# A change to a kernel

A Trainium2 kernel in raw Bass. Each change is traced through the code before it is run; then its result is given, and at the end why.

## The inputs

The reference program's inputs, by name, type and shape:

~~~text
x: float32 [3125, 256]
src: int32 [103125]
dst: int32 [103125]
edge_attr_8: float32 [103125, 8]
edge_weight: float32 [103125]
L0_gnn_Wq: float32 [256, 256]
L0_gnn_Wk: float32 [256, 256]
L0_gnn_Wv: float32 [256, 256]
L0_gnn_Wo: float32 [256, 256]
L0_ffn_router_w1: float32 [256, 128]
L0_ffn_router_b1: float32 [128]
L0_ffn_router_w2: float32 [128, 6]
L0_ffn_router_b2: float32 [6]
L0_ffn_expert_w1: float32 [6, 256, 256]
L0_ffn_expert_b1: float32 [6, 256]
L0_ffn_expert_w2: float32 [6, 256, 256]
L0_ffn_expert_b2: float32 [6, 256]
L0_ffn_expert_w3: float32 [6, 256, 256]
L0_ffn_expert_b3: float32 [6, 256]
L1_gnn_weight: float32 [256, 256]
L1_gnn_attn_l: float32 [4, 64]
L1_gnn_attn_r: float32 [4, 64]
L1_ffn_Wr: float32 [256, 8]
L1_ffn_br: float32 [8]
L1_ffn_W1: float32 [8, 256, 256]
L1_ffn_b1: float32 [8, 256]
L1_ffn_g1: float32 [8, 256]
L1_ffn_be1: float32 [8, 256]
L1_ffn_m1: float32 [8, 256]
L1_ffn_v1: float32 [8, 256]
L1_ffn_W2: float32 [8, 256, 256]
L1_ffn_b2: float32 [8, 256]
L1_ffn_g2: float32 [8, 256]
L1_ffn_be2: float32 [8, 256]
L1_ffn_m2: float32 [8, 256]
L1_ffn_v2: float32 [8, 256]
L1_ffn_Wo: float32 [8, 256, 256]
L1_ffn_bo: float32 [8, 256]
L2_gnn_W: float32 [2, 128, 256]
L2_gnn_b: float32 [2, 128]
L2_gnn_a: float32 [2, 256]
L2_ffn_weight: float32 [256, 256]
L2_ffn_bias: float32 [256]
L3_gnn_W: float32 [256, 256]
L3_gnn_b: float32 [256]
L3_ffn_gamma: float32 [256]
L3_ffn_beta: float32 [256]
L3_ffn_Wr: float32 [256, 8]
L3_ffn_br: float32 [8]
L3_ffn_W1: float32 [8, 256, 512]
L3_ffn_b1: float32 [8, 512]
L3_ffn_W2: float32 [8, 512, 256]
L3_ffn_b2: float32 [8, 256]
~~~

## The kernel

This version passes the check below. Parts that the changes do not touch are left out, as marked.

~~~python
import concourse.bass as bass
from concourse import mybir
from contextlib import ExitStack
fp32 = mybir.dt.float32
i32 = mybir.dt.int32
bf16 = mybir.dt.bfloat16
ALU = mybir.AluOpType
ACT = mybir.ActivationFunctionType
AX = mybir.AxisListType
P = 128
N = 3125
F = 256
E = 103125
TILES = -(-N // P)
NP = TILES * P
GROUP = 5
# ... lines 17 to 22 left out
    def sb(self, name, shape, dt=fp32):
        return self.ctx.enter_context(self.nc.sbuf_tensor(f"{self.name}_{name}", shape, dt))
    def ps(self, name, shape, dt=fp32):
        return self.ctx.enter_context(self.nc.psum_tensor(f"{self.name}_{name}", shape, dt))
    def sem(self, name):
        self.sems.append(self.nc.alloc_semaphore(f"{self.name}_{name}"))
        return self.sems[-1]
# ... lines 30 to 32 left out
def rows(dram, g, n):
    return dram[bass.ds(g * n, n), :].rearrange("(t p) d -> p t d", p=P)
# ... lines 35 to 37 left out
    return bass.IndirectOffsetOnAxis(ap=ap, axis=0)
# ... lines 39 to 41 left out
    row = rows_to.shape[2] if rows_to is not None else sum(o.shape[1] for o in out_drams)
# ... lines 43 to 46 left out
        ident = s.sb("ident", [P, P])
        w = s.sb("w", [P, 2, row])
        bias = s.sb("bias", [P, row]) if bias_dram is not None else None
# ... lines 50 to 59 left out
        prod = s.sb("prod", [P, F]) if dots else None
        og = [s.sb(f"og{v}", [P, GROUP, row]) for v in range(2)] if rows_to is None else None
        tp = s.ps("tp", [P, 3 * 512])
        po = [s.ps(f"po{i}", [P, 1024]) for i in range(2)]
# ... lines 64 to 70 left out
        const_loaded = s.sem("const_loaded")
# ... lines 72 to 81 left out
        tile_out = s.sem("tile_out")
        stored = [s.sem(f"stored{v}") for v in range(2)]
# ... lines 84 to 281 left out
MIX = 4
def moe_phase(nc, name, ident_dram, left, right, x_dram, mixed_dram, out_dram, router, gate, w1, hidden_act, w2, w3, b3,
              beside, inner_norm=None):
    Ex, _, H = w1.shape
    MB = H // P
    deep = w2 is not None
    KC = 2 if deep else MB
    halves = [(0, 3), (3, GROUP)]
# ... lines 290 to 292 left out
        ident = s.sb("ident", [P, P])
# ... lines 294 to 316 left out
        score = s.sb("score", [P, TILES, MIX])
# ... lines 318 to 331 left out
        acc = s.sb("acc", [P, GROUP, F])
        before = s.sb("before", [P, Ex, Ex])
# ... lines 334 to 340 left out
        total = s.sb("total", [P, TILES])
        if gate != "softmax":
            sel = s.sb("sel", [P, TILES, Ex])
            over = s.sb("over", [P, TILES, Ex, Ex])
# ... lines 345 to 349 left out
        const_loaded = s.sem("const_loaded")
# ... lines 351 to 380 left out
        stored = s.sem("stored")
# ... lines 382 to 708 left out
PAIR = 2 * P
REGION = NP + PAIR
SLABS = 3
ROW = F + 4
TARGET_ROW, CHOICE, AHEAD, SHARE = F, F + 1, F + 2, F + 3
def sparse_moe_phase(nc, name, ident_dram, before_dram, x_dram, out_dram, sorted_dram, router, gate, w1, act_1, b1,
                     w2, b2, w3, b3, inner_norm=None, slab=None, clear=None):
    Ex, _, H = w1.shape
    MB = H // P
# ... lines 718 to 720 left out
    BLOCKS = TILES + Ex
# ... lines 722 to 727 left out
    with ExitStack() as ctx:
        s = Scope(nc, ctx, name)
        ident = s.sb("ident", [P, P])
# ... lines 731 to 766 left out
        prior = s.sb("prior", [P, Ex, Ex])
# ... lines 768 to 771 left out
        over_all = s.sb("over", [P, GROUP, Ex, Ex])
# ... lines 773 to 786 left out
        ends = s.sb("ends", [P, Ex])
        shift = s.sb("shift", [P, Ex])
        count = s.sb("count", [P, BLOCKS + 1], i32)
# ... lines 790 to 796 left out
        rows_of = s.sb("rows_of", [P, Ex], i32)
        total = s.sb("total", [P, 1], i32)
# ... lines 799 to 820 left out
        const_loaded = s.sem("const_loaded")
# ... lines 822 to 885 left out
        def blocks_of(eng, run, loaded=None):
# ... lines 887 to 903 left out
        with nc.Block() as block:
# ... lines 905 to 982 left out
                def wait_apart(sem, value):
                    pool.wait_ge(sem, value)
                    pool.sem_inc(pool_waited, 1)
# ... lines 986 to 1004 left out
            def _(act):
# ... lines 1006 to 1011 left out
                for step in range(PARTS + 1):
# ... lines 1013 to 1019 left out
                    if step < PARTS:
# ... lines 1021 to 1026 left out
                        if routed:
                            for i, (t0, t1) in enumerate(halves(step)):
                                act.wait_ge(router_hidden, HALVES[step] + i + 1)
                                act.activation(rh[:, t0 * P:t1 * P], pA[i][:, 0:(t1 - t0) * P], ACT.Relu,
                                               bias=rb1[:, 0:1]).then_inc(router_act, 1)
# ... lines 1032 to 1036 left out
                def run(e, b):
                    for j in range(HID):
                        act.wait_ge(hidden_product, b * HID + (j + 1))
                        if j < MB:
                            to, bias = h1[:, j, :], ha[:, e, j:j + 1]
                        else:
                            to, bias = h2[:, j - MB, :], hb[:, e, j - MB:j - MB + 1]
# ... lines 1044 to 1046 left out
            def _(pe):
# ... lines 1048 to 1124 left out
                def turn():
# ... lines 1126 to 1159 left out
            def _(dve):
                def norm(g):
# ... lines 1162 to 1164 left out
                    for i in range(norms):
                        of = x if i == 0 else xn
# ... lines 1167 to 1188 left out
                def choose(g):
                    mine, n = of_part(g), size(g)
                    wide, pairs = [P, n, Ex], [P, n, Ex, Ex]
                    z, z2, ex, top, both = (v[:, 0:n] for v in (z_all, z2_all, ex_all, top_all, both_all))
                    over, same, numbered = (v[:, 0:n] for v in (over_all, same_all, numbered_all))
# ... lines 1194 to 1403 left out
R = 8
SETS = 4
LAG = 2
SLOTS = 64
MAIN = SLOTS // R
ALL_TILES = TILES + 3
N_EXTRA, EXTRA_BASE = 0, 1
NODE, START, DEGREE, TARGET = 0, 1, 2, 3
EDGE_ROWS = -(-E // P)
BUCKETS = P
HEADS = 8
HD = F // HEADS
MSG = HEADS * (HD + 1)
STATE = MSG + HEADS
EDGE = 1 + HEADS
BIG = 1e30
SCALE = float(HD) ** 0.5
ALL_BODIES = TILES * MAIN + 2 * SETS + SETS
def find_edges(nc, s, perm, edges_dram, edges):
# ... lines 1423 to 1433 left out
    def compute(dve, g):
# ... lines 1435 to 1445 left out
        bias = edges[:].bitcast(fp32)[:, mine, :, 1:EDGE]
# ... lines 1447 to 1450 left out
def front_phase(nc, name, a, ends_dram, keys_dram, order_dram, perm, counts, natural, place, main_bodies, edges, kv_dram,
                q_dram):
    with ExitStack() as ctx:
        s = Scope(nc, ctx, name)
        before = s.sb("before", [P, P])
# ... lines 1456 to 1459 left out
        ends = s.sb("ends", [P, EDGE_ROWS], i32)
# ... lines 1461 to 1465 left out
        row = s.sb("row", [P, TILES], i32)
# ... lines 1467 to 1476 left out
        keys = run[:].bitcast(i32).rearrange("p b k -> p (b k)").rearrange("p (k b) -> p k b", b=P)
        mine = s.sb("mine", [P, BUCKETS])
        total = s.sb("total", [P, BUCKETS])
# ... lines 1480 to 1489 left out
        ident = s.sb("ident", [P, P])
        w = s.sb("w", [P, 2, 3 * F])
        rows_in = [s.sb(f"rows_in{v}", [P, GROUP, F]) for v in range(2)]
        stats = s.sb("stats", [P, GROUP, 6])
        mv = s.sb("mv", [P, GROUP, 2])
        std = s.sb("std", [P, GROUP])
        rstd = s.sb("rstd", [P, GROUP])
# ... lines 1497 to 1503 stand in the diff
        po = [s.ps(f"po{v}", [P, 1024]) for v in range(2)]
        ends_loaded = s.sem("ends_loaded")
        before_loaded = s.sem("before_loaded")
        pool_set = s.sem("pool_set")
# ... lines 1508 to 1519 left out
        const_loaded = s.sem("const_loaded")
# ... lines 1521 to 1527 left out
        tile_out = s.sem("tile_out")
        stored = [s.sem(f"stored{v}") for v in range(2)]
# ... lines 1530 to 1532 left out
        with nc.Block() as block:
            @block.sync
            def _(sp):
                sp.dma_start(ends[:], across(ends_dram, EDGE_ROWS)).then_inc(ends_loaded, 16)
                def load(g):
                    sp.dma_start(rows_in[g % 2][:], rows(a["x"], g, GROUP * P)).then_inc(rows_loaded[g], 16)
                load(0)
                sp.dma_start(ident[:], a["ident"]).then_inc(const_loaded, 16)
                for at, m in enumerate((a["L0_gnn_Wk"], a["L0_gnn_Wv"], a["L0_gnn_Wq"])):
                    sp.dma_start(w[:, :, at * F:(at + 1) * F], m.rearrange("(k p) n -> p k n", p=P)).then_inc(const_loaded, 16)
# ... lines 1543 to 1550 left out
            def _(pool):
                pool.iota(node[:], [[P, ALL_TILES]], base=0, channel_multiplier=1)
                pool.iota(apart[:], [[-1, P]], base=0, channel_multiplier=1, allow_small_or_imprecise_dtypes=True)
                pool.iota(iota_bucket[:], [[1, BUCKETS]], base=0, channel_multiplier=0, allow_small_or_imprecise_dtypes=True)
# ... lines 1555 to 1560 stand in the diff
                pool.drain()
                pool.memset(again[:, :, 0:1], 0.0)
                pool.drain().then_inc(pool_set, 1)
                for k in range(TILES):
                    if k % GROUP == 0:
                        pool.wait_ge(row_ready, k // GROUP + 1)
                    pool.indirect_dma_start(out=keys[:, k, :], out_offset=None, in_=keys_dram,
                                            in_offset=rows_at(row[:, k:k + 1])).then_inc(keys_loaded[k // GROUP], 16)
# ... lines 1569 to 1574 left out
                pool.partition_all_reduce(most[:], degf[:], P, bass.bass_isa.ReduceOp.max).then_inc(most_ready, 1)
# ... lines 1576 to 1578 left out
            def _(act):
                def deviate(g):
                    act.wait_ge(var_ready, g + 1)
                    act.activation(std[:], mv[:, :, 1], ACT.Sqrt, bias=epsb[:, 0:1]).then_inc(std_ready, 1)
                def copy_turned(g):
# ... lines 1584 to 1586 left out
                    act.activation(xT[g % 2][:].rearrange("p t k n -> p (t k n)"), tp[:, 0:2 * GROUP * P],
                                   ACT.Copy).then_inc(xT_ready, 1)
                def take(g, t):
                    at = g * GROUP + t
# ... lines 1591 to 1597 stand in the diff
                deviate(1)
                for g in range(GROUPS):
                    take(g, 0)
                    take(g, 1)
# ... lines 1602 to 1606 left out
                        deviate(2)
                    if g == 2:
                        deviate(4)
# ... lines 1610 to 1617 stand in the diff
            def _(pe):
                def turn(g):
                    pe.wait_ge(xn_ready, g + 1)
                    if g >= 1:
                        pe.wait_ge(xT_ready, g)
                    for t in range(GROUP):
                        for k in range(2):
                            c = (t * 2 + k) * P
                            last = nc.tensor.transpose(tp[:, c:c + P], xn[g % 2][:, t, k * P:(k + 1) * P], ident[:])
                    last.then_inc(turned, 1)
                def product(g, t):
                    at = g * GROUP + t
                    if at >= 2:
                        pe.wait_ge(tile_out, at - 1)
# ... lines 1632 to 1647 left out
                pe.wait_ge(const_loaded, 64)
# ... lines 1649 to 1663 left out
            def _(dve):
# ... lines 1665 to 1672 left out
                def scale(g):
# ... lines 1674 to 1743 left out
                for g in range(GROUPS):
                    of = run[:, :, tiles_of(g)]
# ... lines 1746 to 1775 left out
                dve.tensor_scalar(main_bodies[:], bodies[:, 0:TILES], float(MAIN), None, ALU.min)
                dve.tensor_scalar(table[:, :, N_EXTRA], bodies[0:1, :], float(MAIN), 0.0, ALU.subtract, ALU.max)
# ... lines 1778 to 1787 left out
                scale(4)
                for g in range(GROUPS):
                    mark_unused(dve, g)
# ... lines 1791 to 1809 stand in the diff
        past = all_got[:].rearrange("p s r f -> p (s r f)")[:, 0:ALL_BODIES * TILES]\
# ... lines 1811 to 1867 stand in the diff
                def wait_apart(sem, value):
                    pool.wait_ge(sem, value)
                    pool.sem_inc(pool_waited, 1)
                wait_apart(plan_ready, 1)
# ... lines 1872 to 1942 stand in the diff
                    dve.tensor_scalar(groups[:], groups[:], SETS.bit_length() - 1, None, ALU.logical_shift_right)
                    dve.tensor_reduce(tile[:], past[:], AX.X, ALU.add)
                    dve.drain()
                    dve.tensor_tensor(past[:], past[:], over(main_bodies[:], every, "p (a t) -> p a t", a=1), ALU.mult)
                    dve.drain()
                    dve.tensor_reduce(turn[:], past[:], AX.X, ALU.add)
# ... lines 1949 to 2013 stand in the diff
        edge = s.sb("edge", [P, 1], i32)
# ... lines 2015 to 2022 stand in the diff
        record_ready = s.sem("record_ready")
        own_loaded = s.sem("own_loaded")
        state_loaded = s.sem("state_loaded")
# ... lines 2026 to 2031 left out
        stored = s.sem("stored")
        pool_waited = s.sem("pool_waited")
        def slots(eng, body):
            total = eng.value_load(counts[0:1, (ALL_TILES - 1) * 2 + EXTRA_BASE:(ALL_TILES - 1) * 2 + EXTRA_BASE + 1],
                                   min_val=0, max_val=E)
            with eng.If(total > 0):
                with eng.Fori(0, TILES) as t:
# ... lines 2039 to 2042 left out
        with nc.Block() as block:
            @block.gpsimd
            def _(pool):
                def tile(t, n, base):
                    pool.wait_ge(record_ready, t + 1)
                    pool.sem_inc(pool_waited, 1)
                    pool.indirect_dma_start(out=own[:], out_offset=None, in_=q_dram,
                                            in_offset=rows_at(record[:, NODE:NODE + 1])).then_inc(own_loaded, 16)
                    pool.dma_start(state[:], state_dram[bass.ds(t * P, P), :]).then_inc(state_loaded, 16)
                    with pool.Fori(0, n * R) as i:
                        at = base * R + i + 1
                        pool.wait_ge(edge_ready, at)
                        pool.sem_inc(pool_waited, 1)
# ... lines 2056 to 2058 left out
                        pool.sem_inc(pool_waited, 1)
# ... lines 2060 to 2062 left out
                    pool.sem_inc(pool_waited, 1)
                    pool.dma_start(state_dram[bass.ds(t * P, P), :], state[:]).then_inc(stored, 16)
                    pool.wait_ge(stored, t * 16 + 16)
                slots(pool, tile)
            @block.scalar
            def _(act):
                def tile(t, n, base):
                    with act.Fori(0, n * R) as i:
                        at = base * R + i + 1
                        act.wait_ge(shifted, at)
                        act.activation(weight[:].rearrange("p a h -> p (a h)"), score[:].rearrange("p a h -> p (a h)"),
                                       ACT.Exp).then_inc(weight_ready, 1)
                slots(act, tile)
            @block.vector
            def _(dve):
                sums = state[:, 0:MSG].rearrange("p (h d) -> p h d", h=HEADS)
                peak = state[:, MSG:STATE]
                def over(ap, n):
                    return ap.rearrange("p (h a) -> p h a", a=1).to_broadcast([P, HEADS, n])
                def tile(t, n, base):
                    dve.tensor_copy(record[:].rearrange("p (a c) -> p a c", a=1), perm[:, bass.ds(t, 1), :])
# ... lines 2084 to 2090 left out
                    dve.tensor_scalar(edgef[:], edgef[:], float(SLOTS), None, ALU.add)
                    dve.drain()
                    with dve.Fori(0, n * R) as i:
                        at = base * R + i + 1
                        dve.tensor_scalar(edge[:], edgef[:], float(E), None, ALU.min)
                        dve.drain().then_inc(edge_ready, 1)
                        dve.tensor_tensor(taken[:], edgef[:], endf[:], ALU.is_lt)
                        dve.drain()
# ... lines 2099 to 2107 stand in the diff
                        dve.tensor_scalar(score[:, 0, :], score[:, 0, :], taken[:, 0:1], pen[:, 0:1], ALU.mult, ALU.add)
                        dve.drain()
                        dve.tensor_tensor(top[:], score[:, 0, :], peak, ALU.max)
                        dve.drain()
                        dve.tensor_tensor(score[:, 0, :], score[:, 0, :], top[:], ALU.subtract)
                        dve.tensor_tensor(score[:, 1, :], peak, top[:], ALU.subtract)
                        dve.drain().then_inc(shifted, 1)
                        dve.tensor_copy(peak, top[:])
# ... lines 2116 to 2127 stand in the diff
def own_rows(nc, s, loaded, state_dram, place, natural):
    raw = s.sb("raw", [P, TILES, STATE])
    degree = s.sb("degree", [P, TILES])
    inv = s.sb("inv", [P, GROUP, HEADS])
    def gather(pool):
        for k in range(TILES):
            pool.indirect_dma_start(out=raw[:, k, :], out_offset=None, in_=state_dram[0:NP, :],
                                    in_offset=rows_at(place[:, k:k + 1])).then_inc(loaded[k // GROUP], 16)
    def normalize(dve, g, to, ready):
# ... lines 2137 to 2139 left out
        sums = raw[:, g * GROUP:(g + 1) * GROUP, 0:MSG].rearrange("p t (h d) -> p t h d", h=HEADS)
        dve.reciprocal(inv[:], sums[:, :, :, HD])
# ... lines 2142 to 2151 left out
DENSE = 22
LATE = TILES - DENSE
# ... lines 2154 to 2157 left out
def find_slots(nc, s, natural, links_dram, slots, cell_at, cell_of):
    low, high, weight = slots[:, 0], slots[:, 1], slots[:, 2]
# ... lines 2160 to 2164 left out
    late = slice(DENSE, TILES)
# ... lines 2166 to 2170 left out
    source = s.sb("source", [P, LATE, SLOTS])
# ... lines 2172 to 2209 left out
    def find_cells(dve):
        wide = [P, LATE, SLOTS]
# ... lines 2212 to 2239 left out
def add_cells(s, tables, cell_at, cell_of, rounds):
    added = [[s.sem(f"cells_added{j}_{t}") for t in range(LATE)] for j in range(2)]
    pool_waited = s.sem("cells_waited")
    def run(pool):
        issued = [0, 0]
        for i, j in rounds:
            for t in range(LATE):
                if issued[j] > 0:
                    pool.wait_ge(added[j][t], issued[j] * 16)
                    pool.sem_inc(pool_waited, 1)
# ... lines 2250 to 2253 left out
        for j in range(2):
            for t in range(LATE):
                if issued[j] > 0:
                    pool.wait_ge(added[j][t], issued[j] * 16)
                    pool.sem_inc(pool_waited, 1)
    return run
def table_phase(nc, name, a, slots, count_rows, weight_slabs, xt_dram, left, right_rows, beside):
# ... lines 2261 to 2263 left out
    BOTH = 2 * TILES
    HALF = CHUNK // 2
    AHEAD = 4
    TURNS = -(-BOTH // CHUNK)
    with ExitStack() as ctx:
        s = Scope(nc, ctx, name)
        ident = s.sb("ident", [P, P])
# ... lines 2271 to 2289 left out
        const_loaded = s.sem("const_loaded")
# ... lines 2291 to 2309 left out
        with nc.Block() as block:
            @block.sync
            def _(sp):
                sp.dma_start(ident[:], a["ident"]).then_inc(const_loaded, 16)
# ... lines 2314 to 2342 left out
            def _(dve):
# ... lines 2344 to 2355 left out
                def build(i, v):
# ... lines 2357 to 2362 left out
                    for c in range(CHUNKS):
                        at = slice(c * CHUNK, (c + 1) * CHUNK)
                        to = spread[c % AHEAD]
# ... lines 2366 to 2404 left out
            def _(act):
                def read(i, v):
                    act.wait_ge(slab_stored, i * 16 + 16)
                    for c in range(CHUNKS):
                        act.wait_ge(pairs_summed, i * CHUNKS + (c + (AHEAD + 1)))
                        at = slice(c * CHUNK, (c + 1) * CHUNK)
                        of = p_pair[c % 2][:, :, 0:HALF * 2 * BOTH].rearrange("p b (r n) -> p n b r", r=HALF)
# ... lines 2412 to 2422 left out
def spill_phase(nc, name, perm, counts, src_dram, weight_dram, count_table, weight_table):
    with ExitStack() as ctx:
# ... lines 2425 to 2434 left out
        source = s.sb("source", [P, 1], i32)
        weight = s.sb("weight", [P, 1])
# ... lines 2437 to 2448 left out
        def slots(eng, body):
            total = eng.value_load(counts[0:1, (ALL_TILES - 1) * 2 + EXTRA_BASE:(ALL_TILES - 1) * 2 + EXTRA_BASE + 1],
                                   min_val=0, max_val=E)
# ... lines 2452 to 2522 left out
def edge_phase(nc, name, h, number, cells_of, x_dram, out_dram):
    HEADS = 2
    HD = F // HEADS
    C = HD + 1
    PER = 512 // C
    PASSES = 3
    BLOCKS = -(-TILES // PASSES)
    BANKS = -(-BLOCKS * HEADS // PER)
    passes = [(b, min(b + BLOCKS, TILES)) for b in range(0, TILES, BLOCKS)]
    with ExitStack() as ctx:
# ... lines 2533 to 2540 left out
        fade = s.sb("fade", [P, TILES, HEADS])
# ... lines 2542 to 2560 left out
        out_ready = s.sem("out_ready")
        stored = s.sem("stored")
        def rows_of(dram, b0, b1):
            return dram[b0 * P:b1 * P, :].rearrange("(k p) n -> p k n", p=P)
        with nc.Block() as block:
            @block.sync
            def _(sp):
                for n, (b0, b1) in enumerate(passes):
                    if n > 0:
                        sp.wait_ge(out_ready, n)
                        sp.dma_start(rows_of(out_dram, *passes[n - 1]), x[:, 0:passes[n - 1][1] - passes[n - 1][0], :])\
                            .then_inc(stored, 16)
                        sp.wait_ge(stored, 16 * n)
                    sp.dma_start(x[:, 0:b1 - b0, :], rows_of(x_dram, b0, b1)).then_inc(x_loaded, 16)
                sp.wait_ge(out_ready, PASSES)
                sp.dma_start(rows_of(out_dram, *passes[-1]), x[:, 0:passes[-1][1] - passes[-1][0], :]).then_inc(stored, 16)
                sp.wait_ge(stored, 16 * PASSES)
            @block.gpsimd
            def _(pool):
                pool.memset(zero[:], 0.0)
                pool.drain().then_inc(zero_set, 1)
                for k in range(GROUP):
                    pool.sem_inc(cell_used[k], 1)
                pool.sem_inc(exps_used, 2)
                pool.sem_inc(edge_used, 2)
            @block.scalar
            def _(act):
                act.activation(fade[:], h[:, :, F + HEADS:F + 2 * HEADS], ACT.Exp, scale=-0.2).then_inc(fade_ready, 1)
                act.wait_ge(rows_ready, 1)
                for n, (b0, b1) in enumerate(passes):
                    w = (b1 - b0) * P
                    with act.Fori(0, GROUPS) as g:
                        for k in range(GROUP):
# ... lines 2594 to 2596 left out
                            for v in range(HEADS):
                                act.wait_ge(exps_used, (g * GROUP + (n * TILES + k)) * HEADS + (v + 1))
                                act.activation(steep[v][:, 0:w], number[:, v, b0 * P:b1 * P], ACT.Exp, scale=-0.8,
                                               bias=minus[:, bass.ds(g * GROUP + k, 1), v]).then_inc(exps_ready, 1)
                    act.wait_ge(low_ready, n + 1)
                    act.activation(low[:, 0:(b1 - b0) * F], low[:, 0:(b1 - b0) * F], ACT.Exp).then_inc(low_exp, 1)
            @block.tensor
            def _(pe):
                pe.wait_ge(zero_set, 1)
                pe.wait_ge(rows_ready, 1)
                for n, (b0, b1) in enumerate(passes):
# ... lines 2608 to 2612 left out
                    with pe.Fori(0, GROUPS) as g:
                        for k in range(GROUP):
                            for v in range(HEADS):
                                pe.wait_ge(edge_ready, (g * GROUP + (n * TILES + k)) * HEADS + (v + 1))
                                of = edge[v]
                                for b in range(b1 - b0):
                                    unit = b * HEADS + v
                                    to = unit // PER * 512 + unit % PER * C
# ... lines 2621 to 2629 left out
            def _(dve):
# ... lines 2631 to 2653 left out
                for n, (b0, b1) in enumerate(passes):
# ... lines 2655 to 2682 left out
                    for u0, u1, of in parts(0, HD):
                        dve.tensor_tensor(value[:, u0:u1, :], of,
                                          inv[:, u0:u1].rearrange("p (u a) -> p u a", a=1).to_broadcast([P, u1 - u0, HD]),
                                          ALU.mult)
                    dve.drain().then_inc(sums_read, 1)
                    dve.tensor_scalar(low[:, 0:units * HD], vf, 0.0, None, ALU.min).then_inc(low_ready, 1)
# ... lines 2689 to 2691 left out
                    dve.scalar_tensor_tensor(xf, low[:, 0:units * HD], -1.0, xf, ALU.add, ALU.add)
                    dve.drain().then_inc(out_ready, 1)
def build_program(nc, a, out):
    def dram(name, shape, dt=fp32):
# ... lines 2696 to 2702 stand in the diff
    by_expert = dram("by_expert", (8 * REGION, ROW))
    count_table = dram("count_table", (TABLE_TILES * P * NP, 1))
    weight_table = dram("weight_table", (TABLE_TILES * P * NP, 1))
    count_rows = count_table.rearrange("(r c) a -> r (c a)", c=NP)
    weight_slabs = weight_table.rearrange("(t p n) a -> t p (n a)", p=P, n=NP)
    with nc.sbuf_tensor("perm", [P, ALL_TILES, 4], i32) as perm, \
            nc.sbuf_tensor("counts", [1, ALL_TILES * 2], i32) as counts, \
# ... lines 2710 to 2712 left out
        with nc.sbuf_tensor("edges", [P, TILES, SLOTS, EDGE], i32) as edges:
            front_phase(nc, "front", a, a["dst_ends"], a["dst_key"], order, perm, counts, natural, place, main_bodies, edges,
                        kv, q)
            attention_phase(nc, "gnn0", a, perm, main_bodies, edges, kv, q, state)
        overflow_phase(nc, "over", perm, counts, a["edges"], kv, q, state)
# ... lines 2718 to 2721 left out
        with nc.sbuf_tensor("cell_at", [P, 2, LATE, SLOTS], i32) as cell_at, \
# ... lines 2723 to 2725 left out
            with nc.sbuf_tensor("left", [P, TILES, F + 8], fp32) as left, \
                    nc.sbuf_tensor("right", [P, TILES, F + 8], fp32) as right:
                with nc.sbuf_tensor("slots", [P, 3, SLOT_TILES, SLOTS], fp32) as slots:
# ... lines 2729 to 2789 left out
~~~

## The check

Each version is built for the chip and then run in the instruction-level simulator with its race detector on. The run must end, and the outputs must be finite and agree with the reference within bounds. A version can fail by a data race, a semaphore race, a deadlock, NaN or inf, wrong values, a read of memory that it has not written, or a refusal by the build. The simulator fills memory that was never written with NaN and refuses most reads of bytes that still belong to an earlier tile.

## Change 1, to the kernel above

~~~diff
--- before.py
+++ after.py
@@ -1497,7 +1497,7 @@
         epsb = s.sb("epsb", [P, 1])
         xn = [s.sb(f"xn{v}", [P, GROUP, F]) for v in range(2)]
         xT = [s.sb(f"xT{v}", [P, GROUP, 2, P]) for v in range(2)]
-        og = [s.sb(f"og{v}", [P, GROUP, 3 * F]) for v in range(2)]
+        og = [s.sb(f"og{v}", [P, GROUP, 3 * MSG]) for v in range(2)]
         p_order = s.ps("p_order", [P, 512])
         p_next, p_count = p_order[:, 0:P], p_order[:, P:3 * P]
         tp = s.ps("tp", [P, 3 * 512])
@@ -1555,6 +1555,8 @@
                 pool.memset(epsb[:], EPS)
                 pool.memset(ones[:], 1.0)
                 pool.memset(onesf[:], 1.0)
+                for v in range(2):
+                    pool.memset(og[v][:].rearrange("p t (h d) -> p (t h) d", d=HD + 1)[:, :, HD], 1.0)
                 pool.memset(spare[:], 0)
                 pool.memset(start[:, TILES:TILES + 1], float(E))
                 pool.memset(again[:], 1.0)
@@ -1591,7 +1593,9 @@
                     act.wait_ge(product_ready, at + 1)
                     if t == 0 and g >= 2:
                         act.wait_ge(stored[g % 2], 32 * (g // 2))
-                    act.activation(og[g % 2][:, t, :], po[at % 2][:, 0:3 * F], ACT.Copy).then_inc(tile_out, 1)
+                    to = og[g % 2][:, t, :].rearrange("p (h d) -> p h d", d=HD + 1)
+                    act.activation(to[:, :, 0:HD], po[at % 2][:, 0:3 * F].rearrange("p (h d) -> p h d", d=HD),
+                                   ACT.Copy).then_inc(tile_out, 1)
                 act.wait_ge(pool_set, 1)
                 deviate(0)
                 copy_turned(0)
@@ -1610,8 +1614,8 @@
                     for t in range(2, GROUP):
                         take(g, t)
                     act.wait_ge(tile_out, GROUP * g + GROUP)
-                    act.dma_start(rows(kv_dram, g, GROUP * P), og[g % 2][:, :, 0:2 * F]).then_inc(stored[g % 2], 16)
-                    act.dma_start(rows(q_dram, g, GROUP * P), og[g % 2][:, :, 2 * F:3 * F]).then_inc(stored[g % 2], 16)
+                    act.dma_start(rows(kv_dram, g, GROUP * P), og[g % 2][:, :, 0:2 * MSG]).then_inc(stored[g % 2], 16)
+                    act.dma_start(rows(q_dram, g, GROUP * P), og[g % 2][:, :, 2 * MSG:3 * MSG]).then_inc(stored[g % 2], 16)
                 for v in range(2):
                     act.wait_ge(stored[v], 32 * len(range(v, GROUPS, 2)))
             @block.tensor
@@ -1791,19 +1795,16 @@
 def attention_phase(nc, name, a, perm, main_bodies, edges, kv_dram, q_dram, state_dram):
     with ExitStack() as ctx:
         s = Scope(nc, ctx, name)
-        q = s.sb("q", [P, TILES, F])
-        all_got = s.sb("got", [P, SETS, R, 2 * F])
+        q = s.sb("q", [P, TILES, MSG])
+        all_got = s.sb("got", [P, SETS, R, 2 * MSG])
         got = [all_got[:, k] for k in range(SETS)]
         index = [s.sb(f"index{k}", [P, R], i32) for k in range(SETS)]
-        prod = [s.sb(f"prod{v}", [P, R, HEADS, HD + 1]) for v in range(2)]
-        msg = [s.sb(f"msg{k}", [P, R, HEADS, HD]) for k in range(SETS)]
-        weight = [s.sb(f"weight{k}", [P, R, HEADS]) for k in range(SETS)]
-        weight_sum = s.sb("weight_sum", [P, HEADS])
+        prod = s.sb("prod", [P, R, HEADS, HD])
         score = [s.sb(f"score{v}", [P, R + 1, HEADS]) for v in range(2)]
         keep = [s.sb(f"keep{k}", [P, HEADS]) for k in range(SETS)]
-        out = [s.sb(f"out{k}", [P, STATE]) for k in range(SETS)]
-        peak = [out[k][:, MSG:STATE] for k in range(SETS)]
+        acc = s.sb("acc", [P, TILES + 1, STATE])
         ident = s.sb("ident", [P, P])
+        scaled = s.sb("scaled", [P, P])
         number = s.sb("number", [P, ALL_BODIES])
         ones = s.sb("ones", [P, TILES])
         ends = s.sb("ends", [P, TILES])
@@ -1811,57 +1812,51 @@
             .rearrange("p (b t) -> p b t", t=TILES)
         tile = s.sb("tile", [P, ALL_BODIES])
         turn = s.sb("turn", [P, ALL_BODIES])
-        first = s.sb("first", [P, ALL_BODIES])
-        tile_of = s.sb("tile_of", [P, ALL_BODIES], i32)
+        tile_of = s.sb("tile_of", [P, LAG + ALL_BODIES], i32)
         piece_of = s.sb("piece_of", [P, ALL_BODIES], i32)
+        done_at = s.sb("done_at", [P, TILES], i32)
         groups = s.sb("groups", [P, 1], i32)
         p_msg = [s.ps(f"p_msg{k}", [P, 512]) for k in range(SETS)]
-        p_both = [s.ps(f"p_both{v}", [P, 512]) for v in range(2)]
-        p_q = [p_both[v][:, 0:F] for v in range(2)]
-        p_weight = [p_both[v][:, F:F + R * HEADS] for v in range(2)]
+        p_q = [s.ps(f"p_q{v}", [P, 512]) for v in range(2)]
+        p_weight = [s.ps(f"p_weight{v}", [P, 512]) for v in range(2)]
         const_loaded = s.sem("const_loaded")
+        scaled_ready = s.sem("scaled_ready")
         number_set = s.sem("number_set")
         plan_ready = s.sem("plan_ready")
         q_loaded = s.sem("q_loaded")
         index_ready = s.sem("index_ready")
         gathered = [s.sem(f"gathered{k}") for k in range(SETS)]
-        released = [s.sem(f"released{k}") for k in range(SETS)]
+        summed = [s.sem(f"summed{k}") for k in range(SETS)]
         pool_waited = s.sem("pool_waited")
         staged = s.sem("staged")
         shifted = s.sem("shifted")
         weights_ready = s.sem("weights_ready")
         keep_ready = s.sem("keep_ready")
-        summed = s.sem("summed")
+        msg_ready = s.sem("msg_ready")
         out_ready = s.sem("out_ready")
         stored = s.sem("stored")
-        all_stored = s.sem("all_stored")
         bias = edges[:].bitcast(fp32).rearrange("p t s c -> p (t s) c")
         source = edges[:].rearrange("p t s c -> p (t s) c")
         def group_count(eng):
             return eng.value_load(groups[0:1, 0:1], min_val=1, max_val=TILES * MAIN // SETS)
+        def piece(eng, b):
+            return eng.value_load(piece_of[0:1, bass.ds(b, 1)], min_val=0, max_val=TILES * MAIN - 1)
         with nc.Block() as block:
             @block.sync
             def _(sp):
                 sp.dma_start(ident[:], a["ident"]).then_inc(const_loaded, 16)
                 sp.wait_ge(plan_ready, 1)
-                with sp.Fori(0, group_count(sp)) as g:
-                    for k in range(SETS):
-                        b = g * SETS + k
-                        t = sp.value_load(tile_of[0:1, bass.ds(b, 1)], min_val=0, max_val=TILES)
-                        sp.wait_ge(out_ready, b + (LAG + 1))
-                        sp.wait_ge(stored, 16 * b + 16 * SETS)
-                        sp.dma_start(state_dram[bass.ds(t * P, P), :], out[k][:]).then_inc(stored, 16)
-                sp.wait_ge(stored, group_count(sp) * (16 * SETS) + 16 * SETS)
-                sp.sem_inc(all_stored, 1)
+                for t in range(TILES):
+                    finished = sp.value_load(done_at[0:1, t:t + 1], min_val=1, max_val=TILES * MAIN + LAG)
+                    sp.wait_ge(out_ready, finished)
+                    sp.dma_start(state_dram[t * P:(t + 1) * P, :], acc[:, t, :]).then_inc(stored, 16)
+                sp.wait_ge(stored, 16 * TILES)
             @block.gpsimd
             def _(pool):
                 pool.iota(number[:], [[1, ALL_BODIES]], base=0, channel_multiplier=0, allow_small_or_imprecise_dtypes=True)
                 pool.drain().then_inc(number_set, 1)
                 for k in range(SETS):
-                    pool.sem_inc(released[k], 1)
-                pool.sem_inc(stored, 16 * SETS)
-                pool.sem_inc(summed, LAG)
-                pool.sem_inc(keep_ready, 1)
+                    pool.sem_inc(summed[k], 1)
                 for k in range(TILES):
                     pool.indirect_dma_start(out=q[:, k, :], out_offset=None, in_=q_dram,
                                             in_offset=rows_at(perm[:, k, NODE:NODE + 1])).then_inc(q_loaded, 16)
@@ -1872,71 +1867,59 @@
                 with pool.Fori(0, group_count(pool)) as g:
                     for k in range(SETS):
                         wait_apart(index_ready, g * SETS + (k + 1))
-                        wait_apart(released[k], g + 1)
+                        wait_apart(summed[k], g + 1)
                         for r in range(R):
                             pool.indirect_dma_start(out=got[k][:, r, :], out_offset=None, in_=kv_dram,
                                                     in_offset=rows_at(index[k][:, r:r + 1])).then_inc(gathered[k], 16)
             @block.scalar
             def _(act):
-                def piece(b):
-                    return act.value_load(piece_of[0:1, bass.ds(b, 1)], min_val=0, max_val=TILES * MAIN - 1)
-                def find_index(b, k):
-                    at = piece(b)
-                    act.activation(index[k][:], source[:, bass.ds(at * R, R), 0], ACT.Copy).then_inc(index_ready, 1)
-                def stage(b, v):
-                    at = piece(b)
-                    act.activation(p_q[v].rearrange("p (a n) -> p a n", a=1), q[:, bass.ds(at // MAIN, 1), :],
-                                   ACT.Copy, scale=SCALE)
-                    act.activation(prod[v][:, :, :, HD], bias[:, bass.ds(at * R, R), 1:EDGE], ACT.Copy).then_inc(staged, 1)
                 act.wait_ge(plan_ready, 1)
-                for k in range(SETS):
-                    find_index(k, k)
-                act.wait_ge(q_loaded, 16 * TILES)
-                stage(0, 0)
                 with act.Fori(0, group_count(act)) as g:
                     for k in range(SETS):
                         b, v = g * SETS + k, k % 2
                         act.wait_ge(shifted, b + 1)
-                        act.activation(p_weight[v], score[v][:, 0:R, :].rearrange("p r h -> p (r h)"),
+                        act.activation(p_weight[v][:, 0:R * HEADS], score[v][:, 0:R, :].rearrange("p r h -> p (r h)"),
                                        ACT.Exp).then_inc(weights_ready, 1)
-                        act.activation(score[1 - v][:, R, :], peak[k], ACT.Identity, bias=first[:, bass.ds(b + 1, 1)])
-                        act.activation(keep[k][:], score[v][:, R, :], ACT.Exp)
-                        act.activation(weight[k][:], score[v][:, 0:R, :], ACT.Exp).then_inc(keep_ready, 1)
-                        stage(b + 1, 1 - v)
-                        find_index(b + SETS, k)
+                        act.activation(keep[k][:], score[v][:, R, :], ACT.Exp).then_inc(keep_ready, 1)
             @block.tensor
             def _(pe):
+                def stage(b, v):
+                    rows_of = q[:, bass.ds(piece(pe, b) // MAIN, 1), :].rearrange("p a (h d) -> p (a h) d", h=HEADS)
+                    nc.tensor.matmul(p_q[v][:, 0:F], scaled[:], rows_of[:, :, 0:HD], start=True, stop=True).then_inc(staged, 1)
                 pe.wait_ge(const_loaded, 16)
+                pe.wait_ge(scaled_ready, 1)
                 pe.wait_ge(plan_ready, 1)
+                pe.wait_ge(q_loaded, 16 * TILES)
+                for v in range(2):
+                    stage(v, v)
                 with pe.Fori(0, group_count(pe)) as g:
                     for k in range(SETS):
-                        b = g * SETS + k
-                        pe.wait_ge(released[k], g + 2)
-                        pe.wait_ge(keep_ready, b + 2)
-                        for r in range(0, R, 2):
-                            last = nc.tensor.matmul(p_msg[k][:], ident[:],
-                                                    msg[k][:, r:r + 2].rearrange("p r h d -> p (r h d)"),
-                                                    start=(r == 0), stop=(r == R - 2))
-                        last.then_inc(summed, 1)
+                        b, v = g * SETS + k, k % 2
+                        pe.wait_ge(msg_ready, b + 1)
+                        stage(b + 2, v)
+                        for r in range(R):
+                            last = nc.tensor.matmul(p_msg[k][:, 0:MSG], ident[:], got[k][:, r, MSG:2 * MSG],
+                                                    start=(r == 0), stop=(r == R - 1))
+                        last.then_inc(summed[k], 1)
             @block.vector
             def _(dve):
                 def over(ap, shape, pattern, **kw):
                     return ap.rearrange(pattern, **kw).to_broadcast(shape)
+                def find_index(b, k):
+                    dve.tensor_copy(index[k][:], source[:, bass.ds(piece(dve, b) * R, R), 0]).then_inc(index_ready, 1)
                 def plan():
                     every = [P, ALL_BODIES, TILES]
                     dve.memset(ones[:], 1.0)
-                    dve.memset(score[0][:, R, :], -BIG)
-                    for k in range(SETS):
-                        dve.memset(out[k][:], 0.0)
-                        dve.memset(keep[k][:], 0.0)
+                    dve.memset(tile_of[:, 0:LAG], TILES)
                     for k in range(SETS - LAG, SETS):
                         dve.memset(p_msg[k][:], 0.0)
-                        dve.memset(weight[k][:], 0.0)
+                        dve.memset(keep[k][:], 0.0)
                     dve.drain()
                     dve.tensor_tensor_scan(ends[:], ones[:], main_bodies[:], 0.0, ALU.mult, ALU.add)
                     dve.drain()
                     dve.wait_ge(number_set, 1)
                     dve.tensor_scalar(groups[:], ends[:, TILES - 1:TILES], float(SETS - 1), None, ALU.add)
+                    dve.tensor_scalar(done_at[:], ends[:], float(LAG), None, ALU.add)
                     dve.tensor_tensor(past[:], over(number[:], every, "p (b a) -> p b a", a=1),
                                       over(ends[:], every, "p (a t) -> p a t", a=1), ALU.is_ge)
                     dve.drain()
@@ -1949,65 +1932,75 @@
                     dve.drain()
                     dve.tensor_tensor(turn[:], number[:], turn[:], ALU.subtract)
                     dve.drain()
-                    dve.tensor_scalar(first[:], turn[:], 0.0, -BIG, ALU.is_equal, ALU.mult)
                     dve.scalar_tensor_tensor(turn[:], tile[:], float(MAIN), turn[:], ALU.mult, ALU.add)
                     dve.drain()
                     dve.tensor_scalar(piece_of[:], turn[:], float(TILES * MAIN - 1), None, ALU.min)
-                    dve.tensor_copy(tile_of[:], tile[:])
+                    dve.tensor_copy(tile_of[:, LAG:], tile[:])
                     dve.drain().then_inc(plan_ready, 1)
-                def by_head(ap):
-                    return ap[:, 0:MSG].rearrange("p (h d) -> p h d", h=HEADS)
-                def keep_part(k):
-                    dve.tensor_reduce(weight_sum[:], weight[k % SETS][:].rearrange("p r h -> p h r"), AX.X, ALU.add)
-                    dve.tensor_tensor(by_head(out[k % SETS]), by_head(out[(k - 1) % SETS]),
+                def sums_of(t):
+                    return acc[:, bass.ds(t, 1), 0:MSG].rearrange("p a (h d) -> p (a h) d", h=HEADS)
+                def peak_of(t):
+                    return acc[:, bass.ds(t, 1), MSG:STATE].rearrange("p a h -> p (a h)")
+                def tile_at(b):
+                    return dve.value_load(tile_of[0:1, bass.ds(b, 1)], min_val=0, max_val=TILES)
+                def fade(t, k):
+                    dve.tensor_tensor(sums_of(t), sums_of(t),
                                       over(keep[k % SETS][:], [P, HEADS, HD + 1], "p (h a) -> p h a", a=1), ALU.mult)
-                def add_sums(k, count):
-                    of = by_head(out[k % SETS])
-                    halves = p_msg[k % SETS][:].rearrange("p (r h d) -> p r h d", r=2, h=HEADS)
-                    dve.drain()
-                    dve.tensor_tensor(of[:, :, HD], of[:, :, HD], weight_sum[:], ALU.add)
-                    dve.wait_ge(summed, count)
-                    for i in range(2):
-                        dve.tensor_tensor(of[:, :, 0:HD], of[:, :, 0:HD], halves[:, i], ALU.add)
-                        last = dve.drain()
-                    last.then_inc(out_ready, 1)
+                def add_sums(t, k, times):
+                    dve.wait_ge(summed[k % SETS], times)
+                    dve.tensor_tensor(sums_of(t), sums_of(t),
+                                      p_msg[k % SETS][:, 0:MSG].rearrange("p (h d) -> p h d", h=HEADS), ALU.add)\
+                        .then_inc(out_ready, 1)
                 plan()
+                for k in range(SETS):
+                    find_index(k, k)
+                dve.wait_ge(const_loaded, 16)
+                dve.tensor_scalar(scaled[:], ident[:], SCALE, None, ALU.mult).then_inc(scaled_ready, 1)
+                dve.memset(acc[:, :, 0:MSG], 0.0)
+                dve.memset(acc[:, :, MSG:STATE], -BIG)
+                dve.drain()
                 with dve.Fori(0, group_count(dve)) as g:
                     for k in range(SETS):
                         b, v = g * SETS + k, k % 2
-                        keys = got[k][:, :, 0:F].rearrange("p r (h d) -> p r h d", h=HEADS)
-                        values = got[k][:, :, F:2 * F].rearrange("p r (h d) -> p r h d", h=HEADS)
-                        wide = [P, R, HEADS, HD]
+                        keys = got[k][:, :, 0:MSG].rearrange("p r (h d) -> p r h d", h=HEADS)[:, :, :, 0:HD]
+                        values = got[k][:, :, MSG:2 * MSG].rearrange("p r (h d) -> p r h d", h=HEADS)
                         dve.wait_ge(gathered[k], g * (16 * R) + 16 * R)
                         dve.wait_ge(staged, b + 1)
-                        dve.tensor_tensor(prod[v][:, :, :, 0:HD], keys,
-                                          over(p_q[v], wide, "p (a h d) -> p a h d", a=1, h=HEADS), ALU.mult)
+                        dve.tensor_tensor(prod[:], keys, over(p_q[v][:, 0:F], [P, R, HEADS, HD], "p (a h d) -> p a h d", a=1, h=HEADS),
+                                          ALU.mult)
+                        t, late = tile_at(b + LAG), tile_at(b)
+                        at = piece(dve, b)
+                        dve.tensor_copy(score[v][:, R, :], peak_of(t))
+                        find_index(b + SETS, k)
                         dve.drain()
                         dve.tensor_reduce(score[v][:, 0:R, :].rearrange("p r h -> p (r h)"),
-                                          prod[v][:].rearrange("p r h d -> p (r h) d"), AX.X, ALU.add)
-                        dve.drain()
-                        dve.wait_ge(keep_ready, b + 1)
-                        dve.wait_ge(stored, 16 * b + 16)
-                        dve.tensor_reduce(peak[k], score[v][:].rearrange("p r h -> p h r"), AX.X, ALU.max)
-                        dve.drain()
-                        dve.tensor_tensor(score[v][:], score[v][:], over(peak[k], [P, R + 1, HEADS], "p (a h) -> p a h", a=1),
+                                          prod[:].rearrange("p r h d -> p (r h) d"), AX.X, ALU.add)
+                        dve.drain()
+                        dve.tensor_tensor(score[v][:, 0:R, :], score[v][:, 0:R, :], bias[:, bass.ds(at * R, R), 1:EDGE], ALU.add)
+                        dve.drain()
+                        dve.tensor_reduce(peak_of(t), score[v][:].rearrange("p r h -> p h r"), AX.X, ALU.max)
+                        dve.drain()
+                        dve.tensor_tensor(score[v][:], score[v][:], over(peak_of(t), [P, R + 1, HEADS], "p (a h) -> p a h", a=1),
                                           ALU.subtract).then_inc(shifted, 1)
-                        keep_part(k - LAG)
+                        fade(late, k - LAG)
+                        dve.drain()
                         dve.wait_ge(weights_ready, b + 1)
-                        dve.tensor_tensor(msg[k][:], values,
-                                          over(p_weight[v], wide, "p (r h a) -> p r h a", h=HEADS, a=1),
-                                          ALU.mult).then_inc(released[k], 1)
-                        add_sums(k - LAG, b + 1)
+                        dve.tensor_tensor(values, values,
+                                          over(p_weight[v][:, 0:R * HEADS], [P, R, HEADS, HD + 1], "p (r h a) -> p r h a",
+                                               h=HEADS, a=1), ALU.mult).then_inc(msg_ready, 1)
+                        add_sums(late, k - LAG, g + (2 if k >= LAG else 1))
                 total = group_count(dve) * SETS
-                for late in range(LAG):
-                    dve.wait_ge(keep_ready, total + 1)
-                    keep_part(late - LAG)
-                    add_sums(late - LAG, total + (late + 1))
+                for end in range(LAG):
+                    late = tile_at(total + end)
+                    dve.wait_ge(keep_ready, total)
+                    fade(late, end - LAG)
+                    dve.drain()
+                    add_sums(late, end - LAG, group_count(dve) + 1)
 def overflow_phase(nc, name, perm, counts, edges_dram, kv_dram, q_dram, state_dram):
     with ExitStack() as ctx:
         s = Scope(nc, ctx, name)
         record = s.sb("record", [P, 4], i32)
-        own = s.sb("own", [P, F])
+        own = s.sb("own", [P, MSG])
         state = s.sb("state", [P, STATE])
         edgef = s.sb("edgef", [P, 1])
         endf = s.sb("endf", [P, 1])
@@ -2015,8 +2008,8 @@
         taken = s.sb("taken", [P, 1])
         pen = s.sb("pen", [P, 1])
         one_edge = s.sb("one_edge", [P, EDGE], i32)
-        row = s.sb("row", [P, 2 * F])
-        prod = s.sb("prod", [P, F])
+        row = s.sb("row", [P, 2 * MSG])
+        prod = s.sb("prod", [P, MSG])
         score = s.sb("score", [P, 2, HEADS])
         top = s.sb("top", [P, HEADS])
         weight = s.sb("weight", [P, 2, HEADS])
@@ -2099,9 +2092,10 @@
                         dve.tensor_scalar(pen[:], taken[:], 1.0, BIG, ALU.subtract, ALU.mult)
                         dve.tensor_scalar(edgef[:], edgef[:], 1.0, None, ALU.add)
                         dve.wait_ge(row_loaded, at * 16)
-                        dve.scalar_tensor_tensor(prod[:], row[:, 0:F], SCALE, own[:], ALU.mult, ALU.mult)
-                        dve.drain()
-                        dve.tensor_reduce(score[:, 0, :], prod[:].rearrange("p (h d) -> p h d", h=HEADS), AX.X, ALU.add)
+                        dve.scalar_tensor_tensor(prod[:], row[:, 0:MSG], SCALE, own[:], ALU.mult, ALU.mult)
+                        dve.drain()
+                        dve.tensor_reduce(score[:, 0, :], prod[:].rearrange("p (h d) -> p h d", h=HEADS)[:, :, 0:HD], AX.X,
+                                          ALU.add)
                         dve.drain()
                         dve.tensor_tensor(score[:, 0, :], score[:, 0, :], one_edge[:].bitcast(fp32)[:, 1:EDGE], ALU.add)
                         dve.drain()
@@ -2116,12 +2110,10 @@
                         dve.wait_ge(weight_ready, at)
                         dve.tensor_tensor(sums, sums, over(weight[:, 1, :], HD + 1), ALU.mult)
                         dve.tensor_tensor(prod[:].rearrange("p (h d) -> p h d", h=HEADS),
-                                          row[:, F:2 * F].rearrange("p (h d) -> p h d", h=HEADS), over(weight[:, 0, :], HD),
-                                          ALU.mult)
-                        dve.drain()
-                        dve.tensor_tensor(sums[:, :, 0:HD], sums[:, :, 0:HD], prod[:].rearrange("p (h d) -> p h d", h=HEADS),
-                                          ALU.add)
-                        dve.tensor_tensor(sums[:, :, HD], sums[:, :, HD], weight[:, 0, :], ALU.add)
+                                          row[:, MSG:2 * MSG].rearrange("p (h d) -> p h d", h=HEADS),
+                                          over(weight[:, 0, :], HD + 1), ALU.mult)
+                        dve.drain()
+                        dve.tensor_tensor(sums, sums, prod[:].rearrange("p (h d) -> p h d", h=HEADS), ALU.add)
                         dve.drain()
                     dve.drain().then_inc(tile_done, 1)
                 slots(dve, tile)
@@ -2696,7 +2688,7 @@
         return nc.dram_tensor(name, shape, dt, kind="Internal").ap()
     ident = a["ident"]
     order = dram("order", (NP, 4), i32)
-    kv, q = dram("kv", (NP, 2 * F)), dram("q", (NP, F))
+    kv, q = dram("kv", (NP, 2 * MSG)), dram("q", (NP, MSG))
     state = dram("state", ((TILES + 1) * P, STATE))
     xs = [a["x"]] + [dram(f"x{i}", (NP, F)) for i in range(1, 6)]
     xt = dram("xt", (NP, F + 8))
~~~

### Trace

1. Hunks in order.
- `og` widens to 3 * MSG = 792 (HD = 32, MSG = 8 * 33 = 264, STATE = 272).
- Pool sets the ones columns of `og`.
- `take` writes 24 heads of 32 into a stride of 33.
- The stores become 528 and 264 wide.
- Attention buffers: `q`, `got` widen; `msg`, `weight`, `out` go; `acc` [P, 26, 272] and `scaled` arrive. PSUM becomes `p_msg` x4, `p_q` x2, `p_weight` x2.
- Semaphores: `summed[k]` replaces `released[k]`; `scaled_ready`, `msg_ready` are new.
- SP stores each tile from `acc` at `done_at`. PE stages the query. DVE does indexes, bias, in-place messages, fade and add.
- Overflow and the `kv`, `q` DRAM shapes use MSG.

2. Front. The view `"p t (h d) -> p (t h) d"` gives 120 groups of 33, and column 32 is set to 1. The memsets precede `pool.drain().then_inc(pool_set, 1)`, and ACT begins with `act.wait_ge(pool_set, 1)`. `take` writes columns 0..31 only, so the ones survive every reuse of `og`. Store widths match `kv` (528) and `q` (264). Closed.

3. Space. Removed from attention: `prod` 16896, `msg` 32768, `weight` 1024, `out` 4352. Added: `acc` 28288, `prod` 8192, growth of `q` 800 and `got` 2048, and small ones. The net falls. PSUM is 4 + 2 + 2 = 8 banks of 2 KiB, exactly the eight that exist. `past` needs 212 * 25 = 5300 words inside `got`'s 16896. The front grows by 960 bytes; its total is not printed in full.

4. Plan. `tile_of[0:2]` = 25, and `tile_of[2 + b]` = tile of body b, with padding bodies at 25, the spare row of `acc`. The largest body index touched is 199 + 4 = 203 in 212. Every read of `ends`, `turn` and `tile` follows a drain, and the last drain raises `plan_ready`. The loads of `piece_of` on PE, SP and ACT-free DVE follow that point.

5. Gather cycle. Indexes 0..3 give `index_ready` 4; Pool at body 0 waits 1 and `summed[0]` >= 1, met by its own `sem_inc`. At g = 1, k = 0 it waits `summed[0]` >= 2, which is PE's body 0, after PE has read `got[0]`. Does `find_index(b + SETS, k)` overwrite an index a gather still reads? It stands after `wait_ge(gathered[k], g * 128 + 128)`, the full count of eight gathers. Closed by that wait.

6. PE. `stage(0, 0)`, `stage(1, 1)` make `staged` 2. Body 0 waits `msg_ready` 1, then stages body 2 into `p_q[0]`; DVE's read of `p_q[0]` came before several drains and the message multiply. The rhs is 8 x 32 = 256 columns, in one bank, fp32. The message matmuls write 264 columns with `start=(r == 0)`; each bank has one group, so no zero region is shared. Its earlier reader, `add_sums` two bodies before, is followed by the drains of the next body. `scaled_ready` orders `scaled`.

7. Does DVE read `keep` without a wait in the loop? `fade(late, k - LAG)` at body b reads the `keep` of body b - 2. Body b - 1 waited `weights_ready` >= b, raised by the exponent of body b - 1, which stands after that `keep` write on ACT. The Trainium skill's PSUM page calls the ScalarE queue strict FIFO, and the earlier `staged` increment likewise covered the preceding activation. The same wait covers the reuse of `score[v]`. For bodies 0 and 1, `keep[2]` and `keep[3]` were set to 0 in `plan`.

8. Counts of `summed` in `add_sums`. Body 0 uses `summed[2]` >= 1 (Pool's) and `p_msg[2]` zeroed, into row 25. Body 2 wants `summed[0]` >= 2. Body 4 wants `summed[2]` >= 2. With G groups the tail wants G + 1 on sets 2 and 3: one preset plus G. All are reachable.

9. Store. Body b adds body b - 2, so the last body of tile t, `ends[t] - 1`, is added when `out_ready` reaches `ends[t] + 2`, which is `done_at[t]`. The greatest count is total + 2, supplied by the two tail adds. A tile with no body keeps 0 and -BIG. SP ends on 400 = 16 * 25. How many registers 25 `value_load`s take on SP is not shown.

10. Numbers. `score[R]` holds the old peak; its difference to the new peak gives `keep`, and the first body gives exp(-BIG) = 0. At each body the tile's sums are faded by that body's `keep`, then its message sum is added, in order. Column 32 of the values is 1, so the weight sum arrives with the message. Overflow does the same with 33-wide heads, and its score reduce takes 0:HD only. Values agree.

11. DVE hazards in `acc`. In the loop: `fade(late, ...)`, `dve.drain()`, multiply, `add_sums`. The next body has drains after `prod`, the reduce, the bias and the peak before its `fade`, so a same-tile read of the sums follows a drain. The peak columns 264..271 are disjoint from the sums.

12. The tail. `add_sums` ends in `.then_inc(out_ready, 1)` with no drain; the removed version ended in `last = dve.drain()`. After the last body's `add_sums` come `tile_at(total)`, `wait_ge(keep_ready, total)` and `fade`. Then end = 0's `add_sums` is followed by `tile_at(total + 1)`, the same `keep_ready` wait (already met), and end = 1's `fade`, which reads and writes `sums_of(late)`. Does any line close the read after the write? DVE never waits on `out_ready`; `keep_ready` is ACT's and says nothing of the add. The drain stands after the fade.

13. Do the tiles coincide? The three adds belong to bodies total - 3, total - 2, total - 1. With two or more padding bodies, the last two share row 25. With none or one, neighbours share the last tile unless it has only one body. So an overlap is nearly certain. The VectorE page states that the automatic pipeline flush does not make a same-engine read after write safe without a semaphore or intervening op. Whether the register load or loop exit acts as a barrier is not shown.

14. Weighing. Gathers, banks, counts and values close. The one place no printed line closes is the tail: an `acc` read-modify-write directly behind the undrained add on the same rows. The forecast is a data race there. The main doubt is whether the register load between them orders the engine.

Verdict before the run: it fails with a data race (chance of passing: 46 in 100).

### Result

The version failed with a data race.

~~~text
RaceCondition: Single-core race (core 0)
READ(gnn0_acc) without proper synchronization with prior op WRITE(gnn0_acc) which is DVE instruction #1388, but this READ is only synchronized with DVE instructions through #1386.
Prior Instruction I-2277 : DVE TensorTensor wait:S[gnn0_summed1]>=R[DVE_tmp_2177] out=[dt.float32@gnn0_acc_set:R[DVE_tmp_2271][[7072, 128], [1, 264]]] in=[dt.float32@gnn0_acc_set:R[DVE_tmp_2271][[7072, 128], [1, 264]], dt.float32@gnn0_p_msg1_set:[[512, 128], [1, 264]]] op=AluOpType.add  update:S[gnn0_out_ready]++1
Current Instruction I-2305 : DVE TensorTensor out=[dt.float32@gnn0_acc_set:R[DVE_tmp_2310][[7072, 128], [1, 264]]] in=[dt.float32@gnn0_acc_set:R[DVE_tmp_2310][[7072, 128], [1, 264]], dt.float32@gnn0_keep2_set:[[8, 128], [1, 8], [0, 33]]] op=AluOpType.mult 
~~~

## Trying a fix

Step 12 found it. The add on `p_msg1` with its `summed1` wait is DVE #1388, of the loop's k = 3; the READ is the tail's `fade` on `keep2`, end = 0. DVE is covered only through #1386. The tail needs drains after each add.

~~~diff
--- before.py
+++ after.py
@@ -1990,4 +1990,5 @@
                                                h=HEADS, a=1), ALU.mult).then_inc(msg_ready, 1)
                         add_sums(late, k - LAG, g + (2 if k >= LAG else 1))
+                dve.drain()
                 total = group_count(dve) * SETS
                 for end in range(LAG):
@@ -1997,4 +1998,5 @@
                     dve.drain()
                     add_sums(late, end - LAG, group_count(dve) + 1)
+                    dve.drain()
 def overflow_phase(nc, name, perm, counts, edges_dram, kv_dram, q_dram, state_dram):
     with ExitStack() as ctx:
~~~

The first drain stands between the loop's last add and the tail's first `fade`; the second stands between the two tail adds and also completes the last one. In the loop the next body's drains already do this. No count, semaphore or space total changes. The remaining risk is a second fault in the overflow or later phases, or in values, which this run stopped too early to show. The counts and layouts traced there agree, so a pass is likely. Chance of passing: 88 in 100.

The patched version passed the check.

The run shows that the race on `acc` is gone and that the check finds no second fault behind it; the patched version was not run on a chip. It cures the fault with real order. The drain at the loop's exit and the one between the tail's two adds do the work. The one after end = 1's add precedes no printed DVE access of `acc`.

## Why change 1 failed

The rule is that on DVE a same-engine read after write needs its own ordering: a drain, or a wait that covers the write. A wait on another engine's semaphore supplies it only if that increment follows the write. The message decides the case, and the VectorE page agrees. Before the change, `add_sums` ended in `last = dve.drain()`, which protected every call.

Whether a chip would read stale values is unclear: the page measured a scalar operand and a tail copy, not a full-width reread with a register load and a wait between (not run).

The trace in hindsight. Steps 12 and 13 decided it. Step 12 named both tail pairs; the message shows the first.

Step 4 is false where it says "The loads of `piece_of` on PE, SP": SP loads `done_at`, and only PE and DVE load `piece_of`. Nothing rests on it.

The byte counts in step 3, the `summed` counts in step 8 and the 400 in step 9 recount correctly.

The result settles step 14's doubt: the register load does not order DVE for the checker. The patched version shows that the SP register question of step 9 and the unprinted front total did not stop the build.

To carry over. When a change drops the drain at the end of a helper that updates a buffer in place, check every call site, the loop exit and epilogue included, for a drain, or a wait that covers the write, before the next same-engine read of those bytes.
